# A change to a kernel

A Trainium2 kernel in raw Bass for eight cores. Each change is traced through the code before it is run; then its result is given, and at the end why.

## The inputs

From the reference program:

~~~python
kernel_name = 'mk_seq_postln_d1_jaxref_r8_8a362b'
~~~

The reference program's inputs, by name, type and shape, before any split over the cores:

~~~text
L0_attn_x: float32 [16, 512, 128]
L0_attn_Wq: float32 [128, 128]
L0_attn_bq: float32 [128]
L0_attn_Wk: float32 [128, 128]
L0_attn_bk: float32 [128]
L0_attn_Wv: float32 [128, 128]
L0_attn_bv: float32 [128]
L0_attn_Wo: float32 [128, 128]
L0_attn_bo: float32 [128]
L0_attn_Wks: float32 [128]
L0_attn_bks: float32 []
L0_ffn_gate_w: float32 [8, 128]
L0_ffn_w1: float32 [8, 128, 128]
L0_ffn_w2: float32 [8, 128, 128]
L0_ffn_w3: float32 [8, 128, 128]
L0_ffn_w1s: float32 [1, 128, 128]
L0_ffn_w2s: float32 [1, 128, 128]
L0_ffn_w3s: float32 [1, 128, 128]
~~~

## The kernel

This version passes the check below. Parts that the changes do not touch are left out, as marked.

~~~python
from contextlib import ExitStack
import numpy as np
import concourse.bass as bass
from concourse import mybir
ALU = mybir.AluOpType
ACT = mybir.ActivationFunctionType
F32 = mybir.dt.float32
BF16 = mybir.dt.bfloat16
F32R = mybir.dt.float32r
AX_X = mybir.AxisListType.X
CORES = 8
P = 128
BATCH, T, C = 16, 512, 128
SEQS = BATCH // CORES
HEADS = 16
HS = C // HEADS
KEEP = 64
QB = 64
NBLK = T // QB
NCAND = NBLK - 1
TURNS = SEQS * NBLK
EXPERTS = 8
NE = EXPERTS + 1
HIDDEN = 128
TILES = T // P
UNITS = 2
UT = SEQS * TILES // UNITS
UTOK = UT * P
SCALE = 1.0 / HS ** 0.5
EPS = 1e-5
MASKED = -1e30
KVS = 2 * C + 1
HALVES = 2
GRP = 4
SLOTS = HEADS // GRP
PER_BANK = HEADS // HALVES
PAIRS = PER_BANK // 2
VW = C + HS
VRING = 3
KRING = 3
SHARED = EXPERTS
ORDER = [SHARED] + list(range(EXPERTS))
N_UP = UNITS * NE
BIG = -MASKED
CONST_PARTS = [("ident", P), ("before", P), ("slot", KEEP), ("times", QB), ("head", SLOTS)]
BF16_PARTS = ["ident_bf", "negid_bf", "seen_bf", "future_bf", "minus_same_bf", "mask0"]
LATE_PARTS = [("lower8", EXPERTS * EXPERTS)]
def pairs_of_bf16(a):
    words = np.ascontiguousarray(a, np.float32).view(np.uint32)
    return ((words + 0x8000) >> 16).astype(np.uint16).view(np.float32)
# ... lines 51 to 70 left out
def post_ln_layer(nc, x, x_t, wq_t, bq, w_kvs, b_kvs, wo_t, bo, gate_t, w1, w3, w2, consts, out):
    gate_dram = nc.dram_tensor("gate_dram", (UNITS, EXPERTS, UTOK), F32, kind="Internal").ap()
    with ExitStack() as ctx:
        def sb(name, shape, dt=F32):
            return ctx.enter_context(nc.sbuf_tensor(name, shape, dt))
        def bank(name):
            return ctx.enter_context(nc.psum_tensor(name, [P, 512], F32))
        def sem(name):
            return ctx.enter_context(nc.semaphore(name))
# ... lines 80 to 127 left out
        perm = sb("perm", [P, KEEP])
        mask = sb("mask", [P, SEQS, NCAND, P], BF16)
        rowmax = sb("rowmax", [P, 2, HALVES, PAIRS])
        maxmask = sb("maxmask", [P, 2, HALVES, PAIRS, P], BF16)
# ... lines 132 to 179 left out
        y_out = sem("y_out")
        q_done, kv_done, tp_done, count_done = sem("q_done"), sem("kv_done"), sem("tp_done"), sem("count_done")
        a_done, b_done, o_done, y_done = sem("a_done"), sem("b_done"), sem("o_done"), sem("y_done")
        tiles_done = sem("tiles_done")
# ... lines 184 to 197 left out
        perm_ready, mask_ready, max_ready = sem("perm_ready"), sem("mask_ready"), sem("max_ready")
# ... lines 199 to 208 left out
        N_WEIGHTS = 4
        GROUP = P // GRP
        GROUP_ROWS = [slice(GROUP * g, GROUP * (g + 1)) for g in range(GRP)]
        FIRST = 2
        SPREAD = 16 * SLOTS
        ZEROING = 3
        W_PIECE = NE // 3
        W_PIECES = [(w, slice(e, e + W_PIECE)) for w in range(2) for e in range(0, NE, W_PIECE)]
        W_HI_AT, W_LO_AT = 7, 8
        BY_POOL = (6,)
        N_WARM = 8
        def wait(eng, s, count):
            if count > 0:
                eng.wait_ge(s, count)
        def turn_of(i):
            return i % SEQS, i // SEQS
        def cand_of(k):
            return max(k, 1)
        def nth(s, c):
            return SEQS * (c - 1) + s + 1
        def by_head_dim(ap):
            return ap.rearrange("p (g s d) -> p g d s", g=GRP, s=SLOTS)
        def in_rows(ap):
            return ap.rearrange("p (g d s) -> p g d s", g=GRP, s=SLOTS)
        def slot_rows(h):
            return slice(h, P, SLOTS)
        def nth_tile(s, t):
            return SEQS * t + s + 1
        def place(s, t):
            half = TILES // UNITS
            return t // half, half * s + t % half
        def y_bank(s, t):
            return bank_o if (s, t) == (SEQS - 1, TILES - 1) else bank_m
        def mask_of(s, k):
            return mask0 if k == 0 else mask[:, s, k - 1, :]
        def banks_of(n):
            return bank_a if n % 2 == 0 else bank_b
        def x_of(n):
            return x1t[:, n // NE, :] if n % NE == 0 else xe[:, n % 2, :]
        block = ctx.enter_context(nc.Block())
        @block.sync
        def _(sp):
            sp.dma_start(xt_sb[:, 0, :], x_t[0]).then_inc(xt_in[0], 16)
            sp.dma_start(table[:, 0:n_early], consts[:, 0:n_early]).then_inc(table_in, 16)
            sp.dma_start(xt_sb[:, 1, :], x_t[1]).then_inc(xt_in[1], 16)
            sp.wait_ge(qbd_zeroed, ZEROING)
            for s in range(SEQS):
                sp.wait_ge(q_bf_ready, s + 1)
                for h in range(SLOTS):
                    sp.dma_start(qbd_bf[slot_rows(h), s, FIRST:NBLK, h, :],
                                 q_bf[slot_rows(h), s, FIRST * QB:T].rearrange("p (k q) -> p k q", q=QB)
                                 ).then_inc(spread_bf_in[s], 16)
                sp.wait_ge(q_lo_done, s + 1)
                for h in range(SLOTS):
                    sp.dma_start(qbd_hl[slot_rows(h), s, FIRST:NBLK, :, h, :].rearrange("p k v q -> p (k v) q").bitcast(F32),
                                 q_hl[slot_rows(h), s, FIRST:NBLK].rearrange("p k v q -> p (k v) q").bitcast(F32)
                                 ).then_inc(spread_hl_in[s], 16)
            for s in range(SEQS):
                sp.dma_start(xn_sb[:, s], x[s].rearrange("(t p) c -> p t c", p=P)).then_inc(xn_in, 16)
            sp.dma_start(bo_sb[:], bo.to_broadcast([P, C])).then_inc(bo_in, 16)
            sp.dma_start(wo_sb[:], wo_t).then_inc(wo_in, 16)
            sp.dma_start(table[:, n_early:], consts[:, n_early:]).then_inc(late_in, 16)
            for dst, src in [(gate_w[:], gate_t), (w_in[:, 0], w1), (w_in[:, 1], w3), (w2_sb[:], w2)]:
                sp.dma_start(dst, src).then_inc(weights_in, 16)
            for u in range(UNITS):
                sp.wait_ge(gate_rows_ready, u + 1)
                sp.dma_start(gate_dram[u], gate_rows[:]).then_inc(gate_out, 16)
                sp.wait_ge(gate_out, 16 * u + 16)
                if u == 0:
                    sp.wait_ge(w_lo_ready, len(W_PIECES))
                for e in range(EXPERTS):
                    sp.dma_start(gate_b[u][:, e, :], gate_dram[u, e].partition_broadcast(P)).then_inc(gate_in[u][e], 16)
            half = TILES // UNITS
            for u in range(UNITS):
                sp.wait_ge(y_ready, u + 1)
                for s in range(SEQS):
                    sp.dma_start(out[s].rearrange("(t p) c -> p t c", p=P)[:, half * u:half * (u + 1), :],
                                 y_sb[:, u, half * s:half * (s + 1), :]).then_inc(y_out, 16)
            sp.wait_ge(y_out, 16 * UNITS * SEQS)
        @block.gpsimd
        def _(pool):
            pool.memset(minus_half[:], -0.5).then_inc(half_set, 1)
            pool.memset(eps[:], EPS).then_inc(half_set, 1)
            pool.memset(too_many[:], -(KEEP - 0.5) * BIG).then_inc(half_set, 1)
            pool.memset(vals[:], 0.0).then_inc(vals_zeroed, 1)
            pool.memset(qbd_hl[:, 0, FIRST:NBLK].bitcast(F32), 0.0).then_inc(qbd_zeroed, 1)
            pool.memset(qbd_hl[:, 1, FIRST:NBLK - 3].bitcast(F32), 0.0).then_inc(qbd_zeroed, 1)
            pool.wait_ge(half_set, 3)
            pool.wait_ge(vals_zeroed, 1)
            def spread_lo(s):
                shape = [P, FIRST, SLOTS, QB]
                pool.wait_ge(q_lo_done, s + 1)
                pool.tensor_tensor(
                    qbd_hl[:, s, 0:FIRST, 1], q_hl[:, s, 0:FIRST, 1].unsqueeze(2).to_broadcast(shape),
                    tables["head"].unsqueeze(1).unsqueeze(3).to_broadcast(shape), ALU.mult).then_inc(qlo_ready, 1)
            def chosen(s, c):
                pool.wait_ge(beats_ready, nth(s, c))
                wait(pool, kv_done, nth(s, c) - 1 if c > 1 else s)
                pool.tensor_scalar(perm[:], tables["slot"], wins[:], None, ALU.is_equal).then_inc(perm_ready, 1)
            def max_less_mask(i):
                s, k = turn_of(i)
                if k > 0:
                    pool.wait_ge(mask_ready, nth(s, k))
                for g in range(HALVES):
                    pool.wait_ge(max_ready, HALVES * i + g + 1)
                    wait(pool, b_done, HALVES * (i - 2) + g + 1 if i > 1 else 0)
                    pool.tensor_tensor(maxmask[:, i % 2, g], rowmax[:, i % 2, g].unsqueeze(2).to_broadcast([P, PAIRS, P]),
                                       mask_of(s, k).unsqueeze(1).to_broadcast([P, PAIRS, P]), ALU.add).then_inc(maxmask_ready, 1)
            def spread_values(s, c):
                pool.wait_ge(kvs_ready, nth(s, c))
                wait(pool, o_done, SEQS * (c - VRING) + s + 1 if c > VRING else 0)
                pool.tensor_copy(
                    vals[:, s, c % VRING].rearrange("p (j w) -> p j w", w=VW)[:, :, 0:C].rearrange(
                        "p j (g m) -> p j g m", g=GRP)[:, :, :, 0:HS],
                    kvs[:, s, c % 2, C:2 * C].rearrange("p (g j i) -> p j g i", g=GRP, j=GRP)).then_inc(vals_ready, 1)
            def inverse_deviation(u, sets, moments_ready, per_unit, added, ready):
                pool.wait_ge(moments_ready, per_unit * (u + 1))
                if sets == 0:
                    wait(pool, x1_ready, u)
                pool.tensor_tensor(var[:, sets], mv[:, sets, :, 1], eps[:], ALU.add).then_inc(added, 1)
                pool.wait_ge(added, u + 1)
                pool.tensor_tensor(rstd[:, sets], var[:, sets], minus_half[:], ALU.pow).then_inc(ready, 1)
            def scale_x(n):
                u, e = n // NE, n % NE
                if e == 0:
                    return
                pool.wait_ge(gate_in[u][ORDER[e]], 16)
                wait(pool, x_lo_ready[n % 2], n // 2)
                pool.tensor_tensor(x_of(n), x1t[:, u, :], gate_b[u][:, ORDER[e], :], ALU.mult).then_inc(xe_ready, 1)
            def lower_x(n):
                pool.wait_ge(x_hi_ready, n + 1)
                pool.tensor_tensor(x_lo[:, n % 2, :], x_of(n), x_hi[:, n % 2, :], ALU.subtract).then_inc(x_lo_ready[n % 2], 1)
            pool.wait_ge(table_in, 16)
            for i in range(TURNS + 2):
                s, k = turn_of(i)
                if i < TURNS and k + 1 < NCAND:
                    chosen(s, k + 1)
                if i in (0, 1):
                    spread_values(i, 1)
                    spread_lo(i)
                if 1 <= i and turn_of(i - 1)[1] + 2 <= NCAND:
                    spread_values(turn_of(i - 1)[0], turn_of(i - 1)[1] + 2)
                if i == 12:
                    inverse_deviation(0, 0, mv_ready, UT, var_done, rstd_ready)
                if i < TURNS:
                    max_less_mask(i)
                if i in (4, 5):
                    pool.wait_ge(bo_in, 16)
                    pool.wait_ge(xn_in, 16 * SEQS)
                    pool.tensor_tensor(xn_sb[:, i - 4], xn_sb[:, i - 4], bo_sb[:].unsqueeze(1).to_broadcast([P, TILES, C]),
                                       ALU.add).then_inc(res_ready, 1)
                if 0 <= i - W_LO_AT < len(W_PIECES):
# ... lines 361 to 373 left out
        def _(pe):
            def mm(out_, lhs, rhs, start=True, stop=True):
                return pe.matmul(out_, lhs, rhs, start=start, stop=stop, skip_group_check=True)
            m_read = [kt_lo_ready, 0]
            def use_bank_m(reader, count_after):
                wait(pe, *m_read)
                m_read[:] = reader, count_after
            def turn_rows():
                pe.wait_ge(one_set, 1)
                pe.wait_ge(rows_in, 32)
                mm(bank_b[1][:, 0:KVS], ones_row[:], rows_in_sb[:, C:C + KVS]).then_inc(bias_done, 1)
                pe.wait_ge(bq_row_ready, 1)
                mm(bank_b[0][:, 0:1], bq_row[:], ones_row[:, 0:1]).then_inc(bq_done, 1)
            def queries(s):
                pe.wait_ge(xt_in[s], 16)
                wait(pe, q_lo_done, s)
                mm(bank_o[:], wq_sb[:], xt_sb[:, s, :]).then_inc(q_done, 1)
            def project(s, c):
                if c == 1:
                    pe.wait_ge(xt_in[s], 16)
                    mm(bank_kv[s][:, 0:KVS], xt_sb[:, s, 0:P], wkvs_sb[:]).then_inc(kv_done, 1)
                    return
                pe.wait_ge(mask_ready, nth(s, c - 1))
                mm(bank_kv[s][KEEP:P, 0:KVS], xt_sb[:, s, QB * c:QB * (c + 1)], wkvs_sb[:])
                pe.wait_ge(perm_ready, nth(s, c - 1))
                mm(bank_kv[s][0:KEEP, 0:KVS], perm[:], kvs[:, s, (c - 1) % 2, :]).then_inc(kv_done, 1)
            def turn(s, c):
                pe.wait_ge(kvs_ready, nth(s, c))
                pe.transpose(bank_kv[s][:, 3 * P:4 * P], kvs[:, s, c % 2, 2 * C:KVS].to_broadcast([P, P]), ident)
                use_bank_m(kt_lo_ready, nth(s, c))
                pe.transpose(bank_m[:, 0:P], kvs[:, s, c % 2, 0:C], ident).then_inc(tp_done, 1)
            def count(s, c):
                pe.wait_ge(beats_ready, nth(s, c))
                mm(bank_kv[s][:, 3 * P:4 * P], seen_bf, beats[:], stop=False)
                mm(bank_kv[s][:, 3 * P:4 * P], ident_bf, future_bf, start=False).then_inc(count_done, 1)
            def ready_for_a(i):
                s, k = turn_of(i)
                if k < FIRST:
                    pe.wait_ge(qbf_ready, s + 1)
                else:
                    pe.wait_ge(spread_bf_in[s], SPREAD)
                pe.wait_ge(kt_ready, nth(s, cand_of(k)))
                if k > 0:
                    pe.wait_ge(mask_ready, nth(s, k))
                wait(pe, max_ready, HALVES * i)
            def ready_for_b(i):
                s, k = turn_of(i)
                if k < FIRST:
                    pe.wait_ge(qhi_ready, s + 1)
                    pe.wait_ge(qlo_ready, s + 1)
                else:
                    pe.wait_ge(spread_hl_in[s], SPREAD)
                pe.wait_ge(kt_lo_ready, nth(s, cand_of(k)))
                wait(pe, exp_done, HALVES * i)
            def step_a(i, g, n, first):
                s, k = turn_of(i)
                rows, half = GROUP_ROWS[g], g // 2
                if n == 0:
                    return mm(bank_a[half][:], minus_same_bf[rows, :], mask_of(s, k)[rows, :].unsqueeze(1).to_broadcast([GROUP, PAIRS, P]),
                              start=first, stop=False)
                p = n - 1
                at_ = P * (2 * (g % 2) + p)
                return mm(bank_a[half][:, at_:at_ + P], qbd_bf[rows, s, k, 2 * p:2 * p + 2, :].rearrange("p h q -> p (h q)"),
                          kt_bf[rows, s, cand_of(k) % KRING, :], start=False, stop=not first)
            def step_b(i, g, n, first):
                s, k = turn_of(i)
                rows, half = GROUP_ROWS[g], g // 2
                k_, v = ((kt_hi, 0), (kt_hi, 1), (kt_lo, 0))[n]
                return mm(bank_b[half][:, SLOTS * QB * (g % 2):SLOTS * QB * (g % 2 + 1)], k_[rows, s, cand_of(k) % KRING, :],
                          qbd_hl[rows, s, k, v].rearrange("p h q -> p (h q)"), start=first and n == 0, stop=False)
            def logits(a, b, between):
                if a is not None:
                    ready_for_a(a)
                if b is not None:
                    ready_for_b(b)
                for first, of_b, of_a in ((True, (0, 2), (1, 3)), (False, (1, 3), (0, 2))):
                    if not first:
                        between()
                    for n in range(3):
                        for g in of_b:
                            if b is not None:
                                last = step_b(b, g, n, first)
                                if n == 2 and first:
                                    last.then_inc(tiles_done, 1)
                        for g in of_a:
                            if a is not None:
                                last = step_a(a, g, n, first)
                                if n == 2 and not first:
                                    last.then_inc(a_done, 1)
                                if n == 2 and first:
                                    last.then_inc(tiles_done, 1)
            def subtract_maxima(i):
                for g in range(HALVES):
                    pe.wait_ge(maxmask_ready, HALVES * i + g + 1)
                    for p in range(PAIRS):
                        last = mm(bank_b[g][:, p * P:(p + 1) * P],
                                  maxmask[:, i % 2, g, p], negid_bf,
                                  start=False, stop=p == PAIRS - 1)
                    last.then_inc(b_done, 1)
            def values(i):
                s, k = turn_of(i)
                c = cand_of(k)
                wait(pe, attn_ready, i)
                if i == 0:
                    pe.wait_ge(q_lo_done, SEQS)
                pe.wait_ge(vals_ready, nth(s, c))
                pe.wait_ge(exp_done, HALVES * i + 2)
                if k == 0:
                    pe.wait_ge(weighted, s + 1)
                for col in range(2):
                    for j in range(GRP):
                        for g in range(GRP):
                            rows = slice(32 * g, 32 * g + 32)
                            lhs = ones_head[:, j, :] if col else vals[:, s, c % VRING, C * j + 32 * g:C * j + 32 * g + 32]
                            last = mm(bank_o[rows, QB * col:QB * (col + 1)], lhs, probs[:, i % 2, GRP * g + j, :],
                                      start=col == 0 and j == 0, stop=j == GRP - 1)
                last.then_inc(o_done, 1)
            def project_out(s, t):
                n = nth_tile(s, t)
                pe.wait_ge(attn_ready, SEQS * (2 * t + 1) + s + 1)
                if n == 1:
                    pe.wait_ge(wo_in, 16)
                if n < SEQS * TILES:
                    use_bank_m(z1_ready, n)
                mm(y_bank(s, t)[:, 0:C], attn[:, s].rearrange("p k q -> p (k q)"), wo_sb[:]).then_inc(y_done, 1)
            def turn_x1(u):
                pe.wait_ge(x1_ready, u + 1)
                use_bank_m(x1t_ready, u + 1)
                for t in range(UT):
                    last = pe.transpose(bank_m[:, t * P:(t + 1) * P], x1[:, u, t, :], ident)
                last.then_inc(x1t_done, 1)
            def gate_logits(u):
                use_bank_m(lsub_ready, u + 1)
                for t in range(UT):
                    last = mm(bank_m[:, EXPERTS * t:EXPERTS * (t + 1)], x1t[:, u, t * P:(t + 1) * P], gate_w[:])
                last.then_inc(logit_done, 1)
            def turn_gates(u):
                pe.wait_ge(gate_ready, u + 1)
                use_bank_m(gate_rows_ready, u + 1)
                for t in range(UT):
                    last = pe.transpose(bank_m[0:EXPERTS, t * P:(t + 1) * P], gate[:, t, :], ident)
                last.then_inc(gatet_done, 1)
            def up(n):
                e = ORDER[n % NE]
                if n == 0:
                    pe.wait_ge(max_ready, HALVES * TURNS)
                    pe.wait_ge(w_lo_ready, len(W_PIECES))
                elif n == 1:
                    pe.wait_ge(exp_done, HALVES * TURNS)
                else:
                    pe.wait_ge(hid_ready, n - 1)
                pe.wait_ge(x_lo_ready[n % 2], n // 2 + 1)
                hi, lo = x_hi[:, n % 2, :], x_lo[:, n % 2, :]
                for w, (bank_, done) in enumerate(zip(banks_of(n), (g_done, u_done))):
                    mm(bank_[:], w_hi[:, w, e, :], hi, stop=False)
                    mm(bank_[:], w_hi[:, w, e, :], lo, start=False, stop=False)
                    mm(bank_[:], w_lo[:, w, e, :], hi, start=False).then_inc(done, 1)
            def down(n):
                u, e = n // NE, n % NE
                pe.wait_ge(hid_ready, n + 1)
                if e == 0:
                    pe.wait_ge(mask_ready, nth(SEQS - 1, NCAND))
                    pe.wait_ge(kt_lo_ready, nth(SEQS - 1, NCAND))
                for t in range(UT):
                    last = mm(bank_kv[u][:, t * C:(t + 1) * C], hid[:, n % 2, t * P:(t + 1) * P], w2_sb[:, ORDER[e], :],
                              start=e == 0 and t == 0, stop=e == NE - 1)
                if e == NE - 1:
                    last.then_inc(ffn_done, 1)
            pe.wait_ge(still_zeroed, 1)
            for _ in range(N_WARM):
                mm(bank_a[0][:], still[:, 0:P], still[:])
            turn_rows()
            pe.wait_ge(wkvs_in, 16)
            pe.wait_ge(wkvs_ready, 1)
            project(0, 1)
            pe.wait_ge(wq_ready, 1)
            queries(0)
            pe.wait_ge(table_in, 16)
            turn(0, 1)
            for i in range(TURNS + 2):
                s, k = turn_of(i)
                s1, k1 = turn_of(i - 1)
                if 1 <= i and k1 + 2 <= NCAND:
                    turn(s1, k1 + 2)
                if i <= TURNS:
                    def between():
                        if k < NCAND:
                            count(s, k + 1)
                        pe.wait_ge(tiles_done, HALVES + 2 * HALVES * i if i < TURNS else 2 * HALVES * TURNS)
                    logits(i if i < TURNS else None, i - 1 if i else None, between)
                if i == 0:
                    project(1, 1)
                    queries(1)
                    turn(1, 1)
                if i == 13:
                    gate_logits(0)
                if 1 <= i <= TURNS:
                    subtract_maxima(i - 1)
                if i >= 4 and turn_of(i - 4)[1] % 2 == 1:
                    project_out(turn_of(i - 4)[0], turn_of(i - 4)[1] // 2)
                if i == 14:
                    turn_gates(0)
                if i < TURNS and k + 2 <= NCAND:
                    project(s, k + 2)
                if i == TURNS:
                    up(0)
                if i >= 2:
                    values(i - 2)
                if i == 12:
                    turn_x1(0)
            project_out(0, TILES - 1)
            project_out(1, TILES - 1)
            up(1)
            for n in range(N_UP):
                if 2 <= n + 1 < N_UP:
                    up(n + 1)
                down(n)
                if n == 1:
                    turn_x1(1)
                if n == 2:
                    gate_logits(1)
                if n == 5:
                    turn_gates(1)
        @block.scalar
        def _(act):
            act.dma_start(rows_in_sb[:, 0:C], bq.rearrange("c o -> o c")).then_inc(rows_in, 16)
            act.dma_start(rows_in_sb[:, C:C + KVS], b_kvs).then_inc(rows_in, 16)
            act.dma_start(wk_in_sb[:], w_kvs[:, 0:C]).then_inc(wk_in, 16)
            act.dma_start(wkvs_sb[:, C:KVS], w_kvs[:, C:KVS]).then_inc(wkvs_in, 16)
            act.dma_start(wq_in_sb[:], wq_t).then_inc(wq_in, 16)
            act.wait_ge(half_set, 3)
            act.activation(warm[:], eps[:], ACT.Exp)
            act.wait_ge(wk_in, 16)
            act.activation(in_rows(wkvs_sb[:, 0:C]), by_head_dim(wk_in_sb[:]), ACT.Copy).then_inc(wkvs_ready, 1)
            act.wait_ge(wq_in, 16)
            act.activation(in_rows(wq_sb[:]), by_head_dim(wq_in_sb[:]), ACT.Copy).then_inc(wq_ready, 1)
            def rough_queries(s):
                act.wait_ge(q_done, s + 1)
                act.wait_ge(bq_ready, 1)
                act.activation(q_bf[:, s], bank_o[:], ACT.Identity, bias=bq_sb[:]).then_inc(q_bf_ready, 1)
            def queries(s):
                act.activation(q_hl[:, s, :, 0, :], bank_o[:].rearrange("p (k q) -> p k q", q=QB), ACT.Identity,
                               bias=bq_sb[:]).then_inc(q_ready, 1)
            def keys(s, c):
                act.wait_ge(tp_done, nth(s, c))
                if c > KRING:
                    act.wait_ge(b_done, HALVES * (SEQS * (c - KRING) + s + 1))
                act.activation(kt_hi[:, s, c % KRING, :], bank_m[:, 0:P], ACT.Copy).then_inc(kt_hi_ready, 1)
                act.activation(kt_bf[:, s, c % KRING, :], bank_m[:, 0:P], ACT.Copy).then_inc(kt_ready, 1)
            def masks(s, c):
                act.wait_ge(count_done, nth(s, c))
                act.activation(mask[:, s, c - 1, :], bank_kv[s][:, 3 * P:4 * P], ACT.Relu, bias=too_many[:],
                               scale=BIG).then_inc(mask_ready, 1)
            def exps(i, g):
                act.wait_ge(b_done, HALVES * i + g + 1)
                act.activation(probs[:, i % 2, PER_BANK * g:PER_BANK * (g + 1)].rearrange("p h q -> p (h q)"),
                               bank_b[g][:], ACT.Exp, scale=SCALE).then_inc(exp_done, 1)
            def norm1(u):
                act.wait_ge(shift_ready, u + 1)
                act.wait_ge(rstd_ready, u + 1)
                for t in range(UT):
                    last = act.activation(x1[:, u, t, :], z1[:, u, t, :], ACT.Identity, bias=shift[:, t:t + 1],
                                          scale=rstd[:, 0, t:t + 1])
                last.then_inc(x1_ready, 1)
            def copy_x1t(u):
                act.wait_ge(x1t_done, u + 1)
                act.wait_ge(kv_done, nth(SEQS - 1, NCAND))
                act.activation(x1t[:, u], bank_m[:], ACT.Copy).then_inc(x1t_ready, 1)
            def exp_gates(u):
                act.wait_ge(lsub_ready, u + 1)
                act.activation(lexp[:], lsub[:], ACT.Exp).then_inc(lexp_ready, 1)
            def copy_gates(u):
                act.wait_ge(gatet_done, u + 1)
                wait(act, gate_out, 16 * u)
                act.activation(gate_rows[:], bank_m[0:EXPERTS, :], ACT.Copy).then_inc(gate_rows_ready, 1)
            def upper_x(n):
                if n < 2:
                    act.wait_ge(qhi_ready, SEQS)
                    act.wait_ge(qlo_ready, SEQS)
                    act.wait_ge(spread_hl_in[n], SPREAD)
                    act.wait_ge(b_done, HALVES * SEQS * FIRST)
                wait(act, u_done, n - 1)
                if n % NE:
                    act.wait_ge(xe_ready, n - n // NE)
                else:
                    act.wait_ge(x1t_ready, n // NE + 1)
                act.activation(x_hi[:, n % 2, :], x_of(n), ACT.Copy).then_inc(x_hi_ready, 1)
            def silu(n):
                act.wait_ge(g_done, n + 1)
                if n < 2:
                    act.wait_ge(o_done, TURNS - 1)
                wait(act, hid_ready, n - 1)
                act.activation(silu_g[:, n % 2], banks_of(n)[0][:], ACT.Silu).then_inc(silu_done, 1)
            rough_queries(0)
            keys(0, 1)
            queries(0)
            for i in range(TURNS + 1):
                if 1 <= i and turn_of(i - 1)[1] + 2 <= NCAND:
                    keys(turn_of(i - 1)[0], turn_of(i - 1)[1] + 2)
                if i == 13:
                    copy_x1t(0)
                if i < TURNS and turn_of(i)[1] < NCAND:
                    masks(turn_of(i)[0], turn_of(i)[1] + 1)
                if i == 0:
                    rough_queries(1)
                    keys(1, 1)
                    queries(1)
                for g in range(HALVES):
                    if i >= 1:
                        exps(i - 1, g)
                if i == 12:
                    norm1(0)
                if i == 13:
                    exp_gates(0)
                if i == 14:
                    copy_gates(0)
                if 0 <= i - W_HI_AT < len(W_PIECES):
                    w, of = W_PIECES[i - W_HI_AT]
                    act.wait_ge(weights_in, 16 * N_WEIGHTS)
                    act.activation(w_hi[:, w, of, :], w_in[:, w, of, :], ACT.Copy).then_inc(w_hi_ready, 1)
                if i == 13:
                    upper_x(0)
            upper_x(1)
            for n in range(N_UP):
                silu(n)
                if n < N_UP - 2:
                    upper_x(n + 2)
                if n == 1:
                    norm1(1)
                if n == 2:
                    copy_x1t(1)
                if n == 3:
                    exp_gates(1)
                if n == 5:
                    copy_gates(1)
        @block.vector
        def _(dve):
            dve.memset(still[:], 0.0).then_inc(still_zeroed, 1)
            dve.memset(ones_head[:], 0.0).then_inc(ones_zeroed, 1)
            dve.memset(ones_row[:], 1.0).then_inc(one_set, 1)
            dve.memset(bias_new[0:KEEP, :], 0.0).then_inc(bias_new_zeroed, 1)
            dve.memset(qbd_bf[:, :, FIRST:NBLK].rearrange("p s k h q -> p s (k h q)").bitcast(F32), 0.0)
            dve.wait_ge(rows_in, 32)
            dve.tensor_copy(in_rows(bq_row[:]), by_head_dim(rows_in_sb[:, 0:C])).then_inc(bq_row_ready, 1)
            dve.memset(qbd_hl[:, 1, NBLK - 3:NBLK].bitcast(F32), 0.0).then_inc(qbd_zeroed, 1)
            dve.wait_ge(bias_done, 1)
            dve.tensor_copy(in_rows(bias_all[:, 0:C]), by_head_dim(bank_b[1][:, 0:C])).then_inc(bias_ready, 1)
            dve.tensor_copy(bias_all[:, C:KVS], bank_b[1][:, C:KVS]).then_inc(bias_ready, 1)
            dve.wait_ge(bq_done, 1)
            dve.tensor_copy(bq_sb[:], bank_b[0][:, 0:1]).then_inc(bq_ready, 1)
            dve.wait_ge(ones_zeroed, 1)
            for j in range(GRP):
                dve.memset(ones_head[:, j, HS * j:HS * (j + 1)], 1.0)
            def spread(from_, to, done):
                shape = [P, FIRST, SLOTS, QB]
                dve.tensor_tensor(to, from_.unsqueeze(2).to_broadcast(shape),
                                  tables["head"].unsqueeze(1).unsqueeze(3).to_broadcast(shape), ALU.mult).then_inc(done, 1)
            def spread_bf(s):
                dve.wait_ge(q_bf_ready, s + 1)
                spread(q_bf[:, s, 0:FIRST * QB].rearrange("p (k q) -> p k q", q=QB), qbd_bf[:, s, 0:FIRST], qbf_ready)
            def spread_hi(s):
                spread(q_hl[:, s, 0:FIRST, 0], qbd_hl[:, s, 0:FIRST, 0], qhi_ready)
            def split_q(s):
                dve.wait_ge(q_ready, s + 1)
                dve.scalar_tensor_tensor(q_hl[:, s, :, 1, :], bank_o[:].rearrange("p (k q) -> p k q", q=QB), bq_sb[:],
                                         q_hl[:, s, :, 0, :], ALU.add, ALU.subtract).then_inc(q_lo_done, 1)
            def split_keys(s, c):
                dve.wait_ge(kt_hi_ready, nth(s, c))
                dve.wait_ge(kt_ready, nth(s, c))
                dve.tensor_tensor(kt_lo[:, s, c % KRING, :], bank_m[:, 0:P], kt_hi[:, s, c % KRING, :],
                                  ALU.subtract).then_inc(kt_lo_ready, 1)
            def candidates(s, c):
                dve.wait_ge(kv_done, nth(s, c))
                if c > 2:
                    dve.wait_ge(vals_ready, nth(s, c - 2))
                bias = bias_all if c == 1 else bias_new
                if c == 2 and s == 0:
                    dve.wait_ge(bias_new_ready, 1)
                dve.tensor_tensor(kvs[:, s, c % 2, :], bank_kv[s][:, 0:KVS], bias[:], ALU.add).then_inc(kvs_ready, 1)
            def ranks(s, c):
                dve.wait_ge(tp_done, nth(s, c))
                own = kvs[:, s, c % 2, 2 * C:KVS]
                others = bank_kv[s][:, 3 * P:4 * P]
                dve.scalar_tensor_tensor(ties[:], others, own, tables["before"], ALU.is_equal, ALU.mult).then_inc(ties_done, 1)
                dve.wait_ge(ties_done, nth(s, c))
                wait(dve, count_done, nth(s, c) - 1)
                wait(dve, perm_ready, min(nth(s, c) - 1, SEQS * (NCAND - 1)))
                dve.scalar_tensor_tensor(beats[:], others, own, ties[:], ALU.is_lt, ALU.add,
                                         accum_out=wins[:]).then_inc(beats_ready, 1)
            def maxima(i):
                wait(dve, maxmask_ready, HALVES * (i - 1))
                for g in range(HALVES):
                    dve.wait_ge(a_done, HALVES * i + g + 1)
                    dve.tensor_reduce(rowmax[:, i % 2, g], bank_a[g][:].rearrange("p (a j) -> p a j", a=PAIRS),
                                      AX_X, ALU.max).then_inc(max_ready, 1)
            def normalise(i):
                s, k = turn_of(i)
                dve.wait_ge(o_done, i + 1)
                dve.reciprocal(rden[:], bank_o[:, QB:2 * QB]).then_inc(rden_done, 1)
                dve.wait_ge(rden_done, i + 1)
                if k >= 2 and k % 2 == 0:
                    dve.wait_ge(y_done, nth_tile(s, k // 2 - 1))
                dve.tensor_tensor(attn[:, s, k % 2, :], bank_o[:, 0:QB], rden[:], ALU.mult).then_inc(attn_ready, 1)
            def residual(s, t):
                u, j = place(s, t)
                n = nth_tile(s, t)
                dve.wait_ge(y_done, n)
                if t == 0:
                    dve.wait_ge(res_ready, s + 1)
                dve.tensor_tensor(z1[:, u, j, :], y_bank(s, t)[:, 0:C], xn_sb[:, s, t, :], ALU.add).then_inc(z1_ready, 1)
            def tile_moments(s, t):
                u, j = place(s, t)
                n = nth_tile(s, t)
                dve.wait_ge(z1_ready, n)
                if s == 0 and t == TILES // UNITS:
                    dve.wait_ge(shift_ready, 1)
                dve.bn_stats(stats[:, 0, j, :], z1[:, u, j, :]).then_inc(stats_done, 1)
                dve.wait_ge(stats_done, n)
                dve.bn_aggr(mv[:, 0, j, :], stats[:, 0, j, :]).then_inc(mv_ready, 1)
            def shift1(u):
                dve.wait_ge(rstd_ready, u + 1)
                wait(dve, x1_ready, u)
                dve.scalar_tensor_tensor(shift[:], mv[:, 0, :, 0], -1.0, rstd[:, 0], ALU.mult, ALU.mult).then_inc(shift_ready, 1)
            def norm2_moments(u):
                dve.wait_ge(ffn_done, u + 1)
                dve.tensor_tensor(z2[:, u], bank_kv[u][:].rearrange("p (t c) -> p t c", c=C), x1[:, u], ALU.add).then_inc(z2_ready, 1)
                dve.wait_ge(z2_ready, u + 1)
                for t in range(UT):
                    dve.bn_stats(stats[:, 1, t, :], z2[:, u, t, :]).then_inc(stats2_done, 1)
                dve.wait_ge(stats2_done, UT * (u + 1))
                for t in range(UT):
                    last = dve.bn_aggr(mv[:, 1, t, :], stats[:, 1, t, :])
                last.then_inc(mv2_ready, 1)
            def norm2(u):
                dve.wait_ge(rstd2_ready, u + 1)
                for t in range(UT):
                    last = dve.tensor_scalar(y_sb[:, u, t, :], z2[:, u, t, :], mv[:, 1, t, 0:1], rstd[:, 1, t:t + 1],
                                             ALU.subtract, ALU.mult)
                last.then_inc(y_ready, 1)
            over_e = [P, UT, EXPERTS]
            over_ee = [P, UT, EXPERTS, EXPERTS]
            GATE_STEPS = 9
            def gates_shift(u):
                logits = bank_m[:, 0:UT * EXPERTS].rearrange("p (t e) -> p t e", e=EXPERTS)
                dve.wait_ge(logit_done, u + 1)
                dve.wait_ge(late_in, 16)
                dve.tensor_reduce(lmax[:], logits, AX_X, ALU.max).then_inc(gate_step, 1)
                dve.wait_ge(gate_step, GATE_STEPS * u + 1)
                dve.tensor_tensor(lsub[:], logits, lmax[:].unsqueeze(2).to_broadcast(over_e),
                                  ALU.subtract).then_inc(lsub_ready, 1)
            def gate_chain(u, ins, at_):
                ins.then_inc(gate_step, 1)
                dve.wait_ge(gate_step, GATE_STEPS * u + at_)
            def pairs_of_scores():
                return score[:].unsqueeze(2).to_broadcast(over_ee), score[:].unsqueeze(3).to_broadcast(over_ee)
            def gates_softmax(u):
                dve.wait_ge(lexp_ready, u + 1)
                gate_chain(u, dve.tensor_reduce(lsum[:], lexp[:], AX_X, ALU.add), 2)
                gate_chain(u, dve.reciprocal(linv[:], lsum[:]), 3)
                gate_chain(u, dve.tensor_tensor(score[:], lexp[:], linv[:].unsqueeze(2).to_broadcast(over_e), ALU.mult), 4)
                other, own = pairs_of_scores()
                gate_chain(u, dve.tensor_tensor(equal[:], other, own, ALU.is_equal), 5)
                ee = equal[:].rearrange("p t e f -> p t (e f)")
                gate_chain(u, dve.tensor_tensor(ee, ee, tables["lower8"].unsqueeze(1).to_broadcast(
                    [P, UT, EXPERTS ** 2]), ALU.mult), 6)
            def gates_choose(u):
                other, own = pairs_of_scores()
                gate_chain(u, dve.tensor_tensor(better[:], other, own, ALU.is_gt), 7)
                gate_chain(u, dve.tensor_tensor(better[:], better[:], equal[:], ALU.add), 8)
                gate_chain(u, dve.tensor_reduce(rank8[:], better[:], AX_X, ALU.add), 9)
                dve.scalar_tensor_tensor(gate[:], rank8[:], 1.5, score[:], ALU.is_lt, ALU.mult).then_inc(gate_ready, 1)
            def lower_x(n):
                dve.wait_ge(x_hi_ready, n + 1)
                dve.tensor_tensor(x_lo[:, n % 2, :], x_of(n), x_hi[:, n % 2, :], ALU.subtract).then_inc(x_lo_ready[n % 2], 1)
            def hidden(n):
                dve.wait_ge(silu_done, n + 1)
                dve.wait_ge(u_done, n + 1)
                dve.tensor_tensor(hid[:, n % 2, :], silu_g[:, n % 2], banks_of(n)[1][:], ALU.mult).then_inc(hid_ready, 1)
            def weigh(i):
                dve.wait_ge(exp_done, HALVES * i + 2)
                e = probs[0:QB, i % 2]
                dve.tensor_tensor(e, e, tables["times"][0:QB, :].unsqueeze(1).to_broadcast([QB, HEADS, QB]),
                                  ALU.mult).then_inc(weighted, 1)
            dve.wait_ge(bias_ready, 2)
            dve.wait_ge(bias_new_zeroed, 1)
            dve.tensor_copy(bias_new[KEEP:P, :], bias_all[KEEP:P, :]).then_inc(bias_new_ready, 1)
            candidates(0, 1)
            dve.wait_ge(table_in, 16)
            spread_bf(0)
            ranks(0, 1)
            dve.wait_ge(bq_ready, 1)
            split_q(0)
            for i in range(TURNS + 2):
                s, k = turn_of(i)
                if 0 < i < TURNS and k < NCAND:
                    ranks(s, k + 1)
                if 1 <= i and turn_of(i - 1)[1] + 2 <= NCAND:
                    split_keys(turn_of(i - 1)[0], turn_of(i - 1)[1] + 2)
                if i >= 3:
                    normalise(i - 3)
                if i == 13:
                    gates_shift(0)
                if i == 14:
                    gates_choose(0)
                if i == 12:
                    shift1(0)
                if i < TURNS:
                    maxima(i)
                if i == 0:
                    split_keys(0, 1)
                    spread_hi(0)
                    candidates(1, 1)
                    spread_bf(1)
                    split_q(1)
                    split_keys(1, 1)
                    spread_hi(1)
                if i in (1, 2):
                    weigh(i - 1)
                if i < TURNS and k + 2 <= NCAND:
                    candidates(s, k + 2)
                if i >= 4 and turn_of(i - 4)[1] % 2 == 1:
                    residual(turn_of(i - 4)[0], turn_of(i - 4)[1] // 2)
                    tile_moments(turn_of(i - 4)[0], turn_of(i - 4)[1] // 2)
                if i == 13:
                    gates_softmax(0)
                if i == 15:
                    lower_x(0)
            lower_x(1)
            normalise(TURNS - 1)
            residual(0, TILES - 1)
            residual(1, TILES - 1)
            for n in range(N_UP):
                if n == 1:
                    shift1(1)
                hidden(n)
                if n == 0:
                    tile_moments(0, TILES - 1)
                    tile_moments(1, TILES - 1)
                if n < N_UP - 2 and n + 2 not in BY_POOL:
                    lower_x(n + 2)
                if n == 3:
                    gates_shift(1)
                if n == 4:
                    gates_softmax(1)
                    gates_choose(1)
                if n == NE:
                    norm2_moments(0)
                if n == NE + 4:
                    norm2(0)
            norm2_moments(1)
            norm2(1)
def kernel(**inputs):
    import concourse.bacc as bacc
    from concourse.bass_utils import run_bass_kernel_spmd
    a = {k.replace("L0_", ""): np.asarray(v) for k, v in inputs.items()}
    experts = {n: np.concatenate([a[f"ffn_{n}"], a[f"ffn_{n}s"]]) for n in ("w1", "w3", "w2")}
    split = {"x": a["attn_x"], "x_t": a["attn_x"].transpose(0, 2, 1)}
    repeated = {
        "wq_t": a["attn_Wq"].T,
        "bq": a["attn_bq"][:, None],
        "w_kvs": np.concatenate([a["attn_Wk"].T, a["attn_Wv"].T, a["attn_Wks"][:, None]], axis=1),
        "b_kvs": np.concatenate([a["attn_bk"], a["attn_bv"], a["attn_bks"].reshape(1)])[None, :],
        "wo_t": a["attn_Wo"].T,
        "bo": a["attn_bo"][None, :],
        "gate_t": a["ffn_gate_w"].T,
        "w1": experts["w1"].transpose(1, 0, 2),
        "w3": experts["w3"].transpose(1, 0, 2),
        "w2": experts["w2"].transpose(1, 0, 2),
        "consts": shape_constants(),
    }
    repeated = {n: np.ascontiguousarray(v) for n, v in repeated.items()}
    maps = []
    for core in range(CORES):
        own = {n: np.ascontiguousarray(v[core * SEQS:(core + 1) * SEQS]) for n, v in split.items()}
        maps.append({f"in_{n}": v for n, v in {**own, **repeated}.items()})
    nc = bacc.Bacc("TRN2", target_bir_lowering=False, num_devices=CORES)
    args = [nc.dram_tensor(n, v.shape, mybir.dt.from_np(v.dtype), kind="ExternalInput").ap() for n, v in maps[0].items()]
    args.append(nc.dram_tensor("out_y", (SEQS, T, C), F32, kind="ExternalOutput").ap())
# ... lines 952 to 955 left out
~~~

## The check

Each version is built for the chip and then run in the instruction-level simulator with its race detector on. The run must end, and the outputs must be finite and agree with the reference within bounds. A version can fail by a data race, a semaphore race, a deadlock, NaN or inf, wrong values, a read of memory that it has not written, or a refusal by the build. The simulator fills memory that was never written with NaN and refuses most reads of bytes that still belong to an earlier tile. The race detector takes semaphore waits and drains, with what follows from them, as order. Queue order serves between TensorE's matmuls and transposes, except in the row-tile case below; on another engine it does not order a compute instruction's write after an earlier compute instruction's read, whatever the distance. It also counts as data races, when nothing orders them, two engines on one PSUM bank and 32-partition quadrant, reads included; two matmuls from different row tiles of one tiling mode into one bank and quadrant; and two Pool instructions in which different Q7 cores both read or both write the same 16 partitions, the cores being counted from each operand's start partition. A wait on an engine's compute instruction covers its earlier compute instructions. Most reads of SBUF or PSUM bytes last written under another tensor's name are refused, padding included.

## Change 1, to the kernel above

~~~diff
--- before.py
+++ after.py
@@ -303,7 +303,7 @@
                     tables["head"].unsqueeze(1).unsqueeze(3).to_broadcast(shape), ALU.mult).then_inc(qlo_ready, 1)
             def chosen(s, c):
                 pool.wait_ge(beats_ready, nth(s, c))
-                wait(pool, kv_done, nth(s, c) - 1 if c > 1 else s)
+                wait(pool, kv_done, nth(s, c) + 1 if nth(s, c) > 1 else 0)
                 pool.tensor_scalar(perm[:], tables["slot"], wins[:], None, ALU.is_equal).then_inc(perm_ready, 1)
             def max_less_mask(i):
                 s, k = turn_of(i)
@@ -553,7 +553,7 @@
             for i in range(TURNS + 2):
                 s, k = turn_of(i)
                 s1, k1 = turn_of(i - 1)
-                if 1 <= i and k1 + 2 <= NCAND:
+                if 2 <= i and k1 + 2 <= NCAND:
                     turn(s1, k1 + 2)
                 if i <= TURNS:
                     def between():
@@ -561,6 +561,8 @@
                             count(s, k + 1)
                         pe.wait_ge(tiles_done, HALVES + 2 * HALVES * i if i < TURNS else 2 * HALVES * TURNS)
                     logits(i if i < TURNS else None, i - 1 if i else None, between)
+                if i == 1:
+                    turn(0, 2)
                 if i == 0:
                     project(1, 1)
                     queries(1)
@@ -668,12 +670,14 @@
             keys(0, 1)
             queries(0)
             for i in range(TURNS + 1):
-                if 1 <= i and turn_of(i - 1)[1] + 2 <= NCAND:
+                if 2 <= i and turn_of(i - 1)[1] + 2 <= NCAND:
                     keys(turn_of(i - 1)[0], turn_of(i - 1)[1] + 2)
                 if i == 13:
                     copy_x1t(0)
                 if i < TURNS and turn_of(i)[1] < NCAND:
                     masks(turn_of(i)[0], turn_of(i)[1] + 1)
+                if i == 1:
+                    keys(0, 2)
                 if i == 0:
                     rough_queries(1)
                     keys(1, 1)
@@ -865,9 +869,9 @@
             split_q(0)
             for i in range(TURNS + 2):
                 s, k = turn_of(i)
-                if 0 < i < TURNS and k < NCAND:
+                if 1 < i < TURNS and k < NCAND:
                     ranks(s, k + 1)
-                if 1 <= i and turn_of(i - 1)[1] + 2 <= NCAND:
+                if 2 <= i and turn_of(i - 1)[1] + 2 <= NCAND:
                     split_keys(turn_of(i - 1)[0], turn_of(i - 1)[1] + 2)
                 if i >= 3:
                     normalise(i - 3)
@@ -884,13 +888,17 @@
                     spread_hi(0)
                     candidates(1, 1)
                     spread_bf(1)
-                    split_q(1)
+                    ranks(1, 1)
                     split_keys(1, 1)
-                    spread_hi(1)
+                if i == 1:
+                    split_keys(0, 2)
                 if i in (1, 2):
                     weigh(i - 1)
                 if i < TURNS and k + 2 <= NCAND:
                     candidates(s, k + 2)
+                if i == 0:
+                    split_q(1)
+                    spread_hi(1)
                 if i >= 4 and turn_of(i - 4)[1] % 2 == 1:
                     residual(turn_of(i - 4)[0], turn_of(i - 4)[1] // 2)
                     tile_moments(turn_of(i - 4)[0], turn_of(i - 4)[1] // 2)
~~~

### Trace

1. Inventory, in diff order.
 - `chosen`: the `kv_done` threshold becomes `nth+1` (0 for the first). It guards the single buffer `perm`.
 - PE: the loop's `turn` starts at i=2, and `turn(0, 2)` moves behind `logits` of i=1. It touches `bank_kv[0]` columns 384-511, `bank_m` and `tp_done`.
 - ACT: `keys(0, 2)` moves behind `masks(1, 1)`. It touches `kt_hi`, `kt_bf`, `kt_hi_ready` and `kt_ready`.
 - DVE: the loop's `ranks` starts at i=2 and its `split_keys` also at i=2.
 - DVE at i=0: `ranks(1, 1)` takes the place of `split_q(1)`, and `split_q(1)`/`spread_hi(1)` follow `candidates(0, 2)`.
 - DVE at i=1: `split_keys(0, 2)` comes after `maxima(1)`.

2. Numbering. `nth(s,c)` = 2(c-1)+s+1, so (0,1)=1, (1,1)=2, (0,2)=3, (1,2)=4, (0,7)=13 and (1,7)=14. On PE, `kv_done` reaches 1 before the loop. In i=0 it reaches 2 with `project(1, 1)` and 3 with `project(0, 2)`. After that, trip i brings i+3.

3. Can `chosen` overwrite `perm` while PE still reads it? The perm of number n-1 is read by the project of number n+1, through `pe.wait_ge(perm_ready, nth(s, c - 1))`. In the old text the order came through DVE: `candidates` of number n+1 waited for that `kv_done` before `ranks` of number n. Moving `ranks(1, 1)` ahead of `candidates(0, 2)` breaks that chain for n=2. The new wait for n=2 is `kv_done` >= 3, exactly `project(0, 2)`, which reads perm 1. A middle case, n=7, waits for 8. The last call has k+1=6, so n=12 waits for 13, which is `project(0, 7)`, issued at i=10. The write is ordered on every call.

4. Does that stronger wait form a cycle? For n=2, `project(0, 2)` needs `mask_ready` 1 and `perm_ready` 1. `chosen(0, 1)` has threshold 0 and runs first in Pool's loop. `masks(0, 1)` is ACT's first work in i=0, after `count(0, 1)`. For n=12, `project(0, 7)` needs `perm_ready` 11, one Pool trip earlier. PE's trip 10 also needs `maxmask_ready` from Pool's trip 9, and nothing from Pool's trip 11. There is no cycle.

5. DVE's i=0, run by hand.
 - `maxima(0)` needs `a_done` 2, which comes after `count(0, 1)` in `between`; that needs `beats_ready` 1, from before the loop.
 - `split_keys(0, 1)` gives `kt_lo_ready` 1. `candidates(1, 1)` needs `kv_done` 2 and gives `kvs_ready` 2. `spread_bf(1)` needs ACT's `rough_queries(1)`.
 - `ranks(1, 1)` needs `tp_done` 2. PE's `turn(1, 1)` needs `kvs_ready` 2 and `kt_lo_ready` 1, both given. It also needs `count_done` 1 and `perm_ready` 1.
 - `split_keys(1, 1)` needs `keys(1, 1)`, which needs `tp_done` 2. `candidates(0, 2)` needs `kv_done` 3.
 - `split_q(1)` needs `q_ready` 2 from ACT's i=0.

 PE's path to `project(0, 2)` contains `queries(1)`, which waits for `q_lo_done` 1, not 2. The postponed `split_q(1)` is therefore not on that path.

6. Do the early ranks overwrite `ties`, `beats` or `wins` too soon? DVE queue order does not order a write behind an earlier read, so a wait must. The first use of `ties` by `ranks(1, 1)` follows `maxima(0)`: `a_done` lies after PE's wait on `beats_ready` 1, and that covers the instruction that read `ties`. `beats` is guarded by `count_done` 1, `wins` by `perm_ready` 1. At i=2, `ranks(0, 2)` follows `maxima(1)`, whose `a_done` 4 lies behind `count(1, 1)` waiting on `beats_ready` 2. `count_done` 2 and `perm_ready` 2 guard the others. All three buffers close.

7. Are increments still in number order? `beats_ready`: 1 before the loop, 2 at i=0, 3 at i=2 by `ranks(0, 2)`; i=1 is skipped by `1 < i`. `tp_done`: (0,1), (1,1), (0,2), then `turn(1, 2)` at i=2. `kt_ready` and `kt_lo_ready` follow the same sequence. `mask_ready` keeps (0,1), (1,1). No number is doubled or lost.

8. i=1 on PE. `logits(1, 0)` needs `qbf_ready` 2, `kt_ready` 2, `max_ready` 2, and for b: `qhi_ready` 1, `qlo_ready` 1, `kt_lo_ready` 1. `between` runs `count(1, 1)` on `beats_ready` 2, now given in DVE's i=0. `turn(0, 2)` then needs `kvs_ready` 3 and, through `use_bank_m`, `kt_lo_ready` 2; both come from DVE's i=0. `subtract_maxima(0)` needs `maxmask_ready` 2 from Pool's i=0. `project(1, 2)` needs `mask_ready` 2 and `perm_ready` 2.

9. i=1 on the others. ACT: `masks(1, 1)` needs `count_done` 2, `keys(0, 2)` needs `tp_done` 3, and the exps need `b_done` 2; that is PE's own order. DVE: `maxima(1)` needs `a_done` 4, `split_keys(0, 2)` needs `kt_ready` 3, `weigh(0)` needs `exp_done` 2, `candidates(1, 2)` needs `kv_done` 4. Pool: `chosen(1, 1)`, then `spread_lo(1)` on `q_lo_done` 2, given at the end of DVE's i=0. Each engine's order agrees with the others, so no mutual wait appears.

10. Is there a PSUM collision? The Trainium skill's PSUM page makes two engines on one bank and quadrant at once an error, disjoint columns included. `bank_kv[1]`: `ranks(1, 1)` reads after `tp_done` 2, and `count(1, 1)` waits `beats_ready` 2. ACT reads after `count_done` 2, and `project(1, 2)` waits `mask_ready` 2. `bank_kv[0]`: `turn(0, 2)` writes after `kvs_ready` 3; the ACT read finished before `project(0, 2)` through `mask_ready` 1. `bank_m`: `split_keys(1, 1)` precedes `turn(0, 2)` by `kt_lo_ready` 2, and ACT's `keys(1, 1)` precedes `split_keys(1, 1)`. At i=2, `turn(1, 2)` waits `kt_lo_ready` 3, from DVE's i=1.

11. `bank_o` with the later `split_q(1)`: ACT's reads precede it by `q_ready` 2. The next writer, `values(0)`, has `pe.wait_ge(q_lo_done, SEQS)`. `spread_hi(1)` still follows that `q_ready` wait, so its `q_hl` input is written. PE reads of `qbd_hl` wait on `qhi_ready` 2 and `qlo_ready` 2.

12. Row tiles: `turn(0, 2)` now sits between the tiled logits and `subtract_maxima(0)`, but writes only `bank_kv[0]` and `bank_m`, while the tiles write `bank_a` and `bank_b`. The `tiles_done` counts are untouched.

13. The allocations that may share memory lie partly in unprinted lines; no buffer or shape changes here. The riskiest new access is Pool's write of `perm` for number 2 after the early `ranks(1, 1)`, closed by `wait(pool, kv_done, nth(s, c) + 1 if nth(s, c) > 1 else 0)`. With the ring of waits acyclic in i=0, i=1 and at n=12, the forecast is a pass.

Verdict before the run: it passes the check (chance of passing: 90 in 100).

### Result

The version passed the check.

## Why change 1 passed

A near version failed with a data race:

~~~text
RaceCondition: Single-core race (core 0)
WRITE(perm) without proper synchronization with prior op READ(perm) which is PE instruction #34, but this WRITE is only synchronized with PE instructions through #32.
Prior Instruction I-448 :  PE Matmult wait:S[perm_ready]>=1 out=[dt.float32@bank_kv0_set:[[512, 64], [1, 257]]] in=[dt.float32@kvs_set+257:[[1028, 128], [1, 257]], dt.float32@perm_set:[[64, 128], [1, 64]]] start_tensor_calc=True stop_tensor_calc=True tile_size=(128, 64) tile_position=(0, 0)  update:S[kv_done]++1
[cut]
~~~

From that version to this one:

~~~diff
--- before.py
+++ after.py
@@ -304,5 +304,5 @@
             def chosen(s, c):
                 pool.wait_ge(beats_ready, nth(s, c))
-                wait(pool, kv_done, nth(s, c) - 1 if c > 1 else s)
+                wait(pool, kv_done, nth(s, c) + 1 if nth(s, c) > 1 else 0)
                 pool.tensor_scalar(perm[:], tables["slot"], wins[:], None, ALU.is_equal).then_inc(perm_ready, 1)
             def max_less_mask(i):
~~~

The easiest place to break was `perm`, a single buffer. `project(0, 2)` reads the first selection, and `chosen(1, 1)` then overwrites it. In the original kernel the Pool wait for that call was only `kv_done` >= 1. Order came from DVE instead: `candidates(0, 2)` waited for `kv_done` 3 in trip 0, before `ranks(1, 1)` in trip 1 released Pool through `beats_ready`.

The change puts `ranks(1, 1)` ahead of `candidates(0, 2)`, so that chain is gone. `wait(pool, kv_done, nth(s, c) + 1 if nth(s, c) > 1 else 0)` restores it directly: the call with `nth` 2 waits for 3, the count that `project(0, 2)` itself raises.

The near version differs only in that line. Its message names a read of `perm` by a matmul into `bank_kv0_set` that waited for `perm_ready` >= 1, which is `project(0, 2)`. The write is ordered only through PE #32, while the read is #34. Counting PE's matmuls and transposes from the first warm-up, #32 is the last transpose of `turn(1, 1)`, reached through `tp_done` and `beats_ready`, and #34 is the second matmul of `project(0, 2)`; the late write is therefore `chosen(1, 1)`. The deciding rule comes from the stated check and the message: a write needs semaphore order after an earlier read on another engine. The stronger wait closes no cycle, because all that `project(0, 2)` needs from Pool's loop is `perm_ready` 1, raised by the call before.

The trace in hindsight. The forecast was right. Step 3 decided it: it found the broken DVE chain and matched threshold 3 to `project(0, 2)`. Its other counts hold on recount: 8 for `nth` 7, and 13 for `nth` 12, raised by `project(0, 7)` at i=10. Steps 4, 5, 8 and 9 traced the waits, and the finished run settles the deadlock doubt for the simulator. Step 6 rightly closed `ties`, `beats` and `wins` through `a_done`, `count_done` and `perm_ready`. Step 13 noted that allocations lie partly in left-out lines, but did not rest the forecast on them. Behaviour on a chip is not run.

To carry over. When an instruction that releases the writer of a single buffer is moved ahead of another wait on its own engine, check whether that wait was what ordered the buffer's last reader. If so, a wait of the writer on the count that this reader raises, checked for a cycle, restores the order.
